# A change to a kernel

A Trainium2 kernel in raw Bass. Each change is traced through the code before it is run; then its result is given, and at the end why.

## The inputs

From the reference program:

~~~python
kernel_name = 'mk_audio_tower_d1_tok_audfeat4096_r4_a85da6'
~~~

The reference program's inputs, by name, type and shape:

~~~text
x: float32 [32, 750, 320]
L0_tok_w1: float32 [1024, 2560]
L0_tok_w2: float32 [1024, 512]
L0_tok_ln_pre_w: float32 [2560]
L0_tok_ln_post_w: float32 [1024]
L0_attn_wq_a: float32 [256, 1024]
L0_attn_q_a_ln_w: float32 [256]
L0_attn_wq_b: float32 [4096, 256]
L0_attn_wkv_a: float32 [128, 1024]
L0_attn_kv_a_ln_w: float32 [64]
L0_attn_wkv_b: float32 [6144, 64]
L0_attn_wo: float32 [1024, 4096]
L0_ffn_base_W: float32 [1024, 1024]
L0_ffn_base_b: float32 [1024]
L0_ffn_router_W: float32 [15, 1024]
L0_ffn_router_b: float32 [15]
L0_ffn_A: float32 [8, 16, 1024]
L0_ffn_B: float32 [8, 1024, 16]
L0_ffn_expert_map: int32 [15]
~~~

## The kernel

This version passes the check below. Parts that the changes do not touch are left out, as marked.

~~~python
import itertools
import math
from contextlib import ExitStack
import numpy as np
import concourse.bass as bass
from concourse import mybir
F32 = mybir.dt.float32
F32R = mybir.dt.float32r
BF16 = mybir.dt.bfloat16
I32 = mybir.dt.int32
ALU = mybir.AluOpType
ACT = mybir.ActivationFunctionType
AX = mybir.AxisListType
P = 128
BATCH, SEQ = 32, 94
TOK = BATCH * SEQ
TILES = -(-TOK // P)
TOKP = TILES * P
DIN = 2560
KIN = DIN // P
HID = 512
DM = 1024
KM = DM // P
QR, KR, RO = 256, 64, 64
NH = 32
PAIRS = NH // 2
# ... lines 27 to 29 left out
EXP, RANK = 8, 16
NR = 2 * EXP - 1
RMS_EPS, LN_EPS = 1e-6, 1e-5
SCALE = float((NOPE + RO) ** -0.5 * (0.1 * math.log(128.0) + 1.0) ** 2)
# ... lines 34 to 37 left out
def stage(k, m, d, unroll, n):
    place = (m - d) % unroll
# ... lines 40 to 44 left out
def first(item, n):
    return isinstance(item, int) and item < n
def run_steps(eng, n, depth, unroll, body, last=0, at=None):
# ... lines 48 to 62 left out
        self.eng, self.sem, self.per_step = eng, sem, per_step
# ... lines 64 to 89 left out
class Memory:
# ... lines 91 to 94 left out
    def sb(self, name, shape, dt=F32):
        return self.ctx.enter_context(self.nc.sbuf_tensor(f"{self.name}_{name}", shape, dt))
    def ps(self, name, shape, dt=F32):
        return self.ctx.enter_context(self.nc.psum_tensor(f"{self.name}_{name}", shape, dt))
    def sem(self, name):
        s = self.nc.alloc_semaphore(f"{self.name}_{name}")
        self.given.append(s)
        return s
    def clear(self):
        self.nc.clear_and_free_semaphores(self.given)
        self.nc.all_engine_barrier()
    def stored(self, name, n):
        return [Memory.whole.enter_context(self.nc.semaphore(f"{self.name}_{name}{i}")) for i in range(n)]
    def sems(self, name, n):
        return [self.sem(f"{name}{i}") for i in range(n)]
class Splitter:
    RING = 4
# ... lines 112 to 114 left out
        mem = Memory(nc, Memory.whole, "split")
# ... lines 116 to 122 left out
        part.of, part.raw, part.sources = self, raw, sources
        part.before, part.loads, part.ring = self.done, list(self.loads), len(raw)
# ... lines 125 to 129 left out
class WeightPieces:
# ... lines 131 to 139 left out
    def split_hi(self, act, n):
# ... lines 141 to 144 left out
        self.of.nc.scalar.activation(hi, self.at(n), ACT.Copy, **by).then_inc(self.of.hi_done, 1)
    def split_lo(self, dve, n):
# ... lines 147 to 149 left out
        if factor is None:
            ins = nc.vector.tensor_tensor(lo, self.at(n), hi, ALU.subtract)
        else:
            ins = nc.vector.scalar_tensor_tensor(lo, self.at(n), factor, hi, ALU.mult, ALU.subtract)
        ins.then_inc(self.of.lo_done, 1)
    def wait(self, eng, n):
        eng.wait_ge(self.of.lo_done, self.before + n + 1)
def three_pass(nc, outs, xhi, xlo, his, los, start, stop, onto=False):
    for x, ws, a, b in ((xlo, his, start, False), (xhi, los, False, False), (xhi, his, False, stop)):
# ... lines 159 to 166 stand in the diff
    link(nc.vector.tensor_scalar(yi, vi, 1, None, ALU.arith_shift_right))
    link(nc.vector.tensor_scalar(yi, yi, -1, 0x5F3759DF, ALU.mult, ALU.add))
    for _ in range(3):
        link(nc.vector.tensor_tensor(t, y, y, ALU.mult))
        link(nc.vector.tensor_tensor(t, t, w, ALU.mult))
        link(nc.vector.scalar_tensor_tensor(y, t, 1.5, y, ALU.add, ALU.mult))
class Product:
    def __init__(self, a, b, into, minus_a=False, minus_b=False):
        self.a, self.b, self.into = a, b, into
# ... lines 176 to 187 stand in the diff
]
class Slots:
    def __init__(self, n):
        self.n, self.at = n, []
# ... lines 192 to 195 left out
        return k % self.n
    def uses(self, k):
# ... lines 198 to 211 stand in the diff
        assert HID == 512
        s_hi = ow.hi + [mem.sb(f"s_hi{i}", [P, HID], F32R)[:] for i in range(len(ow.hi), NS)]
        s_lo = ow.lo + [mem.sb(f"s_lo{i}", [P, HID], F32R)[:] for i in range(len(ow.lo), NS)]
        t_hi = [mem.sb(f"t_hi{i}", [P, W], F32R) for i in range(NT)]
        t_lo = [mem.sb(f"t_lo{i}", [P, W], F32R) for i in range(NT)]
# ... lines 217 to 229 stand in the diff
        fac_in = mem.sem("fac_in")
        ident_in = mem.sem("ident_in")
        ones_set = mem.sem("ones_set")
        zero_set = mem.sem("zero_set")
        both_done = mem.sem("both_done")
# ... lines 235 to 240 left out
        sum_done = mem.sem("sum_done")
        s_hi_done = mem.sem("s_hi_done")
# ... lines 243 to 259 stand in the diff
            return s // (PAIR * KH), (s // KH) % PAIR, s % KH
        def cols(pr, half):
            a, w = TOKC[2 * pr + half]
            return slice(a, a + w)
        def width(pr):
            return TOKC[2 * pr][1]
        def is_sum(s):
            return len(SEVEN[place(s)[0]].b) == 2
        sums = [s for s in range(STEPS) if is_sum(s)]
        nth_sum = {s: n for n, s in enumerate(sums)}
# ... lines 270 to 276 stand in the diff
        x_of = {s: [raws.take(s) for _ in SEVEN[place(s)[0]].b] for s in range(STEPS)}
        w_slots = Slots(NWR)
# ... lines 279 to 285 stand in the diff
                begins[KH * (PAIR * (p - 1) + pr) + at] = KH * p + kk
        ends = {s + len(SEVEN[q // KH].a): q for s, q in begins.items()}
        sums_at = {s + 1: q for s, q in begins.items() if q in w_sums}
        last_of = {}
        for g in range(NI * PAIR):
            for mh, nh, how in SEVEN[g // PAIR].into:
# ... lines 292 to 315 stand in the diff
        def half(c, mh):
            a, w = TOKC[c]
            return c_t[:, MB * mh:MB * mh + MB, a:a + w]
        @block.sync
        def _(sp):
            def load_weights(q):
                p, kk = SEVEN[q // KH], q % KH
                for k, (mh, kh) in zip(w_of[q], p.a):
# ... lines 324 to 326 left out
                    sp.dma_start(w_raw[w_slots.slot(k)],
                                 d["w1"][:, KH * kh + kk, HID * mh:HID * mh + HID]).then_inc(w_in[w_slots.slot(k)], 16)
            def load_x(s):
                i, pr, kk = place(s)
                for k, (kh, nh) in zip(x_of[s], SEVEN[i].b):
                    old = raws.before(k)
                    if old is not None:
                        if is_sum(old):
                            sp.wait_ge(both_done, nth_sum[old] + 1)
# ... lines 336 to 339 left out
                    sp.dma_start(raw[raws.slot(k)][:, 0:width(pr)],
                                 d["x_f"][:, KH * kh + kk, cols(pr, nh)]).then_inc(raw_in[raws.slot(k)], 16)
            def store(c):
# ... lines 343 to 349 stand in the diff
                if s == 1:
                    sp.dma_start(ident[:], d["ident"]).then_inc(ident_in, 16)
# ... lines 352 to 355 left out
                if s == STEPS - KH:
                    sp.wait_ge(s_lo_done, NI * KH)
                    sp.wait_ge(rate_made, len(TOKC))
# ... lines 359 to 384 stand in the diff
                if is_sum(s):
                    n = nth_sum[s]
                    for k in x_of[s]:
                        pool.wait_ge(raw_in[raws.slot(k)], 16 * raws.uses(k))
                    if n >= 2:
                        pool.wait_ge(lo_done, sums[n - 2] + 1)
                    a, b = (raw[raws.slot(k)][:, 0:w] for k in x_of[s])
                    nc.gpsimd.tensor_tensor(both[n % 2][:, 0:w], a, b, SEVEN[i].op_b).then_inc(both_done, 1)
                if s in sums_at:
                    weights_sum(sums_at[s])
                if s in by_pool:
# ... lines 396 to 400 left out
                    if n > 0 and by_pool[n - 1] != s - 1 or i == 2:
                        pool.wait_ge(sq_added, sum(1 for x in by_dve if x < s))
# ... lines 403 to 405 left out
        def _(act):
            act.wait_ge(fac_in, 16)
            def first_piece(q):
                p, kk = SEVEN[q // KH], q % KH
# ... lines 410 to 419 left out
            def free_slot(q):
                if q >= NS:
                    i, kk = (q - NS) // KH, (q - NS) % KH
# ... lines 423 to 429 left out
            for s in range(STEPS):
                i, pr, kk = place(s)
# ... lines 432 to 434 left out
                if is_sum(s):
                    act.wait_ge(both_done, nth_sum[s] + 1)
                    src = both[nth_sum[s] % 2][:, 0:w]
                else:
                    k = x_of[s][0]
                    act.wait_ge(raw_in[raws.slot(k)], 16 * raws.uses(k))
                    src = raw[raws.slot(k)][:, 0:w]
                if s >= NT:
                    act.wait_ge(used, s - NT + 1)
                nc.scalar.activation(t_hi[s % NT][:, 0:w], src, ACT.Copy).then_inc(hi_done, 1)
                if s in squared:
# ... lines 446 to 450 left out
                    else:
                        dst = sq[sq_of[s]][:, 0:w]
                        if adders.index(s) >= 2:
                            old = adders[adders.index(s) - 2]
                            if old in by_dve:
                                act.wait_ge(sq_added, by_dve.index(old) + 1)
                            else:
                                act.wait_ge(sq_pooled, by_pool.index(old) + 1)
                    nc.scalar.activation(dst, raw[raws.slot(k)][:, 0:w], ACT.Square).then_inc(sq_done, 1)
                if s in begins:
                    first_piece(begins[s])
# ... lines 462 to 472 stand in the diff
                    act.wait_ge(gate_scaled, nth_gate[c] + 1)
                    nc.scalar.activation(half(c, HIGH), half(c, HIGH), ACT.Silu).then_inc(silu_done, 1)
        @block.vector
        def _(dve):
            link = Link(dve, link_sem, 12)
            dve.wait_ge(fac_in, 16)
            def weights_lo(q):
                p, kk = SEVEN[q // KH], q % KH
                dve.wait_ge(s_hi_done, q + 1)
                if len(p.a) == 1:
                    k = w_of[q][0]
                    at = KH * p.a[0][1] + kk
                    ins = nc.vector.scalar_tensor_tensor(s_lo[q % NS], w_raw[w_slots.slot(k)], fac[:, at:at + 1],
                                                         s_hi[q % NS], ALU.mult, ALU.subtract)
                else:
                    ins = nc.vector.tensor_tensor(s_lo[q % NS], w_raw[w_slots.slot(w_of[q][0])], s_hi[q % NS],
                                                  ALU.subtract)
                ins.then_inc(s_lo_done, 1)
            def take(g, m):
                i, pr = g // PAIR, g % PAIR
                w = width(pr)
                if g == NI * PAIR - 1:
                    dve.wait_ge(last_made, m + 1)
                else:
                    dve.wait_ge(used, KH * g + KH)
# ... lines 498 to 520 stand in the diff
                i, pr, kk = place(s)
                w = width(pr)
                g = s // KH
# ... lines 524 to 526 left out
                if is_sum(s):
                    src = both[nth_sum[s] % 2][:, 0:w]
                else:
                    src = raw[raws.slot(x_of[s][0])][:, 0:w]
                nc.vector.tensor_tensor(t_lo[s % NT][:, 0:w], src, t_hi[s % NT][:, 0:w], ALU.subtract).then_inc(lo_done, 1)
                if s in by_dve:
# ... lines 533 to 537 left out
                    if n > 0 and by_dve[n - 1] != s - 1:
                        dve.wait_ge(sq_pooled, sum(1 for x in by_pool if x < s))
                    acc = ssq[:, cols(pr, nh)]
# ... lines 541 to 572 stand in the diff
            a, w = TOKC[4]
            for m in range(MB):
                take(g - 1, m)
                dve.wait_ge(taken, 4 * (g - 1) + m + 1)
                nc.vector.tensor_tensor(c_t[:, m, a:a + w], c_t[:, m, a:a + w], c_t[:, MB + m, a:a + w],
# ... lines 578 to 626 stand in the diff
                        pe.wait_ge(lo_done, s + 1)
                    th, tl = t_hi[s % NT][:, 0:w], t_lo[s % NT][:, 0:w]
                    o = ps[(NI * PAIR - 1) % 2][m][:, 0:w]
                    sh, sl = (x[q % NS][:, P * m:P * m + P] for x in (s_hi, s_lo))
                    nc.tensor.matmul(o, sh, tl, start=False, stop=False)
                    nc.tensor.matmul(o, sl, th, start=False, stop=False)
# ... lines 633 to 650 stand in the diff
        NG = 6
        g_hi = [mem.sb(f"g_hi{i}", [P, 4, P], F32R) for i in range(NG)]
        g_lo = [mem.sb(f"g_lo{i}", [P, 4, P], F32R) for i in range(NG)]
        junk = mem.sb("junk", [P, DM], BF16)
        junk_a = mem.sb("junk_a", [P, QR + KR], BF16)
        ms = [mem.sb(f"ms{i}", [P, 3]) for i in range(2)]
        root = [mem.sb(f"root{i}", [P, 4]) for i in range(2)]
# ... lines 658 to 664 stand in the diff
        turns = [mem.sb(f"turns{i}", [P, 2, RO]) for i in range(2)]
        by_cos = mem.sb("by_cos", [P, RO])
        by_sin = mem.sb("by_sin", [P, RO])
        wqn = [mem.sb(f"wqn{i}", [P, QR]) for i in range(2)]
        wk = [mem.sb(f"wk{i}", [P, KR]) for i in range(2)]
        wqp = [mem.sb(f"wqp{i}", [P, 2, P]) for i in range(2)]
# ... lines 671 to 676 stand in the diff
        ws.into([(w2_hi[:, n, :], w2_lo[:, n, :], None) for n in range(4)])
        ps_y = [mem.ps(f"ps_y{i}", [P, DM]) for i in range(2)]
        ps_a = [mem.ps(f"ps_a{i}", [P, 512]) for i in range(2)]
        ps_d = mem.ps("ps_d", [P, 512])
        ps_f = mem.ps("ps_f", [P, 512])
        eps = mem.sb("eps", [P, 1])
        eps_set = mem.sem("eps_set")
        const_in = mem.sem("const_in")
        g_in = mem.sems("g_in", 2)
        ghi_done = mem.sem("ghi_done")
        glo_done = mem.sem("glo_done")
        y_made = mem.sem("y_made")
        ysq_done = mem.sem("ysq_done")
        yroot_done = mem.sem("yroot_done")
# ... lines 691 to 697 left out
        ones_set = mem.sem("ones_set")
# ... lines 699 to 723 left out
        link_sem = mem.sem("link")
# ... lines 725 to 731 left out
        assert PAIRS == TILES // U * len(FOLD)
        def fold(k, m, at=D_F):
            s = stage(k, m, at, U, TILES)
            if s is None or s[1] not in FOLD:
                return None
            f = FOLD[s[1]]
# ... lines 738 to 752 stand in the diff
                s = stage(k, m, D_A, U, TILES)
                if s is not None:
# ... lines 755 to 759 left out
                if s is not None:
# ... lines 761 to 766 left out
                    if first(p, 1):
                        ws.wait(sp, NW - 1)
# ... lines 769 to 828 left out
        def _(act):
# ... lines 830 to 832 left out
            def spread():
                act.wait_ge(const_in, 64)
                for n in range(KM):
                    act.wait_ge(centred, n + 1)
                    nc.scalar.activation(wa[:, n, :], wa[:, n, :], ACT.Copy,
                                         scale=post_col[:, n:n + 1]).then_inc(wp_done, 1)
            def fold_hi():
                for j in range(4):
                    act.wait_ge(wga_made, j + 1)
                    if j + 2 < 4:
                        act.dma_start(w2n[j % 2], d["w2n"][:, j + 2]).then_inc(w2n_in[j % 2], 16)
                    nc.scalar.activation(wga_hi[:, j, :], ps_a[j % 2][:, 0:W], ACT.Copy).then_inc(wga_hi_done, 1)
            def fold_half(f, n):
# ... lines 846 to 849 left out
                nc.scalar.activation(wv_out[b][:, 512 * n:512 * n + 512], ps_f[:], ACT.Copy).then_inc(f_out, 1)
            def body(k, m):
                s = stage(k, m, 0, U, TILES)
                if s is not None:
# ... lines 854 to 863 stand in the diff
                f = fold(k, m)
                if f is not None:
# ... lines 866 to 871 left out
                    for c in range(2):
                        last = nc.scalar.activation(wq_out[b][:, c, 0:P], ps_f[:, P * c:P * c + P], ACT.Copy,
# ... lines 874 to 878 left out
                if s is not None:
# ... lines 880 to 885 left out
                        act.wait_ge(norm_done, t - 1)
                    act.wait_ge(z_done, t + 1)
# ... lines 888 to 894 stand in the diff
                    act.wait_ge(r_done, t + 1)
                    if not first(t, 2):
                        act.wait_ge(y_stored[b], 16 * nth(kb, u) - 16)
                    nc.scalar.activation(y[b], z[:], ACT.Copy, scale=vec[b][:, 1:2]).then_inc(y_done, 1)
                    act.wait_ge(yvar_done, t + 1)
                    nc.scalar.activation(root[b][:, 3:4], vec[b][:, 6:7], ACT.Sqrt).then_inc(yvroot_done, 1)
# ... lines 901 to 922 left out
                if s is not None:
# ... lines 924 to 928 left out
                    nc.scalar.activation(k_t[:, cols], ps_d[:, 2 * P:3 * P], ACT.Copy).then_inc(qhi_done, 1)
            run_steps(act, TILES, DEPTH, U, body)
        @block.vector
        def _(dve):
            link = Link(dve, link_sem, 19)
            def centre():
                dve.wait_ge(mean_made, 1)
                for n in range(KM):
                    nc.vector.tensor_tensor(wa[:, n, :], wa[:, n, :], ps_d[:, 0:W], ALU.subtract).then_inc(centred, 1)
            def fold_lo():
                for j in range(4):
                    dve.wait_ge(wga_hi_done, j + 1)
                    nc.vector.tensor_tensor(wga_lo[:, j, :], ps_a[j % 2][:, 0:W], wga_hi[:, j, :],
                                            ALU.subtract).then_inc(wga_lo_done, 1)
            def body(k, m):
                s = stage(k, m, 0, U, TILES)
                if s is not None:
                    t, u, kb = s
# ... lines 947 to 953 stand in the diff
                            ws.split_lo(dve, n)
                if isinstance(k, int) and k == 0 and m == CENTRE_AT:
                    centre()
                s = stage(k, m, D_Y, U, TILES)
                if s is not None:
# ... lines 959 to 968 left out
                    nc.vector.bn_stats(bn[:, 0:6], z[:, 0:512])
                    link(nc.vector.bn_stats(bn[:, 6:12], z[:, 512:1024]))
# ... lines 971 to 977 stand in the diff
                    link.settle()
                    link(nc.vector.bn_aggr(v[:, 4:6], bn[:]))
                    link(nc.vector.scalar_tensor_tensor(v[:, 3:4], v[:, 1:2], v[:, 1:2], v[:, 5:6], ALU.mult, ALU.mult))
                    nc.vector.tensor_scalar(v[:, 6:7], v[:, 3:4], LN_EPS, None, ALU.add).then_inc(yvar_done, 1)
                    dve.wait_ge(yvroot_done, t + 1)
                    nc.vector.tensor_scalar(v[:, 15:16], v[:, 6:7], -0.5, None, ALU.mult)
                    link(nc.vector.reciprocal(v[:, 7:8], root[b][:, 3:4]))
# ... lines 985 to 1024 left out
        def _(pe):
# ... lines 1026 to 1063 left out
            def body(k, m):
# ... lines 1065 to 1105 left out
                if s is not None:
# ... lines 1107 to 1112 left out
                    for j in range(3):
                        last = nc.tensor.transpose(ps_d[:, P * j:P * j + P], qk[u % 2][:, P * j:P * j + P], ident[:])
                    last.then_inc(qk_turned, 1)
            run_steps(pe, TILES, DEPTH, U, body)
# ... lines 1117 to 1131 stand in the diff
        swapped = mem.sb("swapped", [P, GT])
        by_sin = mem.sb("by_sin", [P, GT])
        top = mem.sb("top", [P, 8])
        bias = [mem.sb(f"bias{i}", [P, 8]) for i in range(2)]
# ... lines 1136 to 1142 left out
        zero = mem.sb("zero", [P, PAIRS, TOKP - TOK])
# ... lines 1144 to 1292 left out
        def _(act):
# ... lines 1294 to 1304 left out
            def body(k, m):
# ... lines 1306 to 1333 left out
                if s is not None:
                    j, u, kb = s
                    act.wait_ge(bias_done, j + 1)
                    for h in range(2):
                        for b in range(GB):
                            n = GB * h + b
                            part = slice(SEQ * b, SEQ * b + SEQ)
                            last = nc.scalar.activation(prob[u % NPR][0:SEQ, h, part], prob[u % NPR][0:SEQ, h, part], ACT.Exp,
                                                        bias=bias[u % 2][0:SEQ, n:n + 1], scale=SCALE,
# ... lines 1343 to 1456 left out
class OutWeights:
    SLOTS, EARLY, KB = 14, 8, 8
    def __init__(self, nc, mem, ring, source):
        self.nc, self.source = nc, source
        self.raw = [r[:, 512 * i:512 * i + 512] for r in ring for i in range(2)]
# ... lines 1462 to 1469 left out
        self.used = mem.sem("used")
        self.total = self.KB * len(OUT_SEVEN)
        taken, turn = [[] for _ in self.raw], itertools.cycle(range(len(self.raw)))
# ... lines 1473 to 1480 left out
        self.sums = [q for q in range(self.total) if len(self.of[q]) == 2]
# ... lines 1482 to 1484 left out
    def at(self, q, n=0):
# ... lines 1486 to 1534 left out
class OutRaw:
    SLOTS, PAIR = 8, TILES // 2
    def __init__(self, nc, mem, source):
        self.nc, self.source = nc, source
        self.all = mem.sb("raw", [P, self.SLOTS, 512])
        self.raw = [self.all[:, i, :].rearrange("p (k n) -> p k n", n=P) for i in range(self.SLOTS)]
        self.raw_in = mem.sems("raw_in", self.SLOTS)
        self.both_done = mem.sem("both_done")
# ... lines 1543 to 1546 left out
        self.sums = [s for s in range(self.steps) if len(self.of[s]) == 2]
    def place(self, s):
        return s // (2 * self.PAIR), s // 2 % self.PAIR, s % 2
# ... lines 1550 to 1553 left out
    def at(self, s, n=0):
# ... lines 1555 to 1559 left out
        i, pr, half = self.place(s)
# ... lines 1561 to 1571 left out
    Product([(0, 0)], [(0, 1), (1, 1)], [(0, 1, ADD), (1, 1, ADD)], minus_b=True),
    Product([(1, 1)], [(1, 0), (0, 0)], [(0, 0, ADD), (1, 0, ADD)], minus_b=True),
    Product([(1, 0), (1, 1)], [(0, 0)], [(1, 0, ADD), (1, 1, SUB_)]),
    Product([(0, 0), (1, 1)], [(0, 0), (1, 1)], [(0, 0, ADD), (1, 1, ADD)]),
    Product([(1, 0), (0, 0)], [(0, 0), (0, 1)], [(1, 1, ADD)], minus_a=True),
    Product([(0, 0), (0, 1)], [(1, 1)], [(0, 0, SUB_), (0, 1, ADD)]),
    Product([(0, 1), (1, 1)], [(1, 0), (1, 1)], [(0, 0, ADD)], minus_a=True),
]
def attn_out(nc, d, ow, ox, wf, tiles, h_in):
    NT, NB = 5, 8
    with ExitStack() as ctx:
        mem = Memory(nc, ctx, "out")
        ow.more(mem)
        c_t = tiles + [mem.sb(f"c_t{i}", [P, DM])[:] for i in range(len(tiles), TILES)]
        t_hi = [mem.sb(f"t_hi{i}", [P, 4, P], F32R) for i in range(NT)]
        t_lo = [mem.sb(f"t_lo{i}", [P, 4, P], F32R) for i in range(NT)]
        ps = [mem.ps(f"ps{i}", [P, 512]) for i in range(NB)]
        y_in = mem.sems("y_in", 4)
        hi_done = mem.sem("hi_done")
        taken = mem.sem("taken")
        h_stored = mem.sem("h_stored")
        block = ctx.enter_context(nc.Block())
        STEPS, PAIR, KB = ox.steps, ox.PAIR, ow.KB
# ... lines 1595 to 1602 left out
        for at, qs in splits.items():
            loads.setdefault(max(0, at - 3), []).extend(qs)
        adds = {}
        for at, qs in splits.items():
# ... lines 1607 to 1662 left out
        def _(dve):
            def take(g):
# ... lines 1665 to 1670 left out
                for mh, nh, how in OUT_SEVEN[i].into:
                    c = c_t[ox.tile(mh, pr)][:, 512 * nh:512 * nh + 512]
                    ins = nc.vector.tensor_tensor(c, c, ps[g % NB][:], ALU.add if how == ADD else ALU.subtract)
# ... lines 1674 to 1685 left out
        def _(pe):
            for s in range(STEPS):
                i, pr, half = ox.place(s)
# ... lines 1689 to 1692 left out
                for j in range(4):
                    kk = 4 * half + j
# ... lines 1695 to 1703 left out
FW = DM + ER + NR + 1
# ... lines 1705 to 1707 left out
def ffn(nc, d, wf, h, h_in, ident):
    with ExitStack() as ctx:
        mem = Memory(nc, ctx, "ffn")
        w_hi = mem.sb("w_hi", [P, KM, FW], F32R)
        w_lo = mem.sb("w_lo", [P, KM, FW], F32R)
# ... lines 1713 to 1716 left out
        bias = mem.sb("bias", [P, DM])
# ... lines 1718 to 1722 left out
        place = mem.sb("place", [P, EXP, NR])
# ... lines 1724 to 1732 left out
        pr = mem.sb("pr", [P, NR])
# ... lines 1734 to 1761 left out
        link_sem = mem.sem("link")
# ... lines 1763 to 1767 left out
        def nth(kb, u, per):
            return kb * (U // per) + u // per + 1
# ... lines 1770 to 1839 left out
        def _(dve):
            link = Link(dve, link_sem, INV_SQRT_LINKS + 4 + 11)
            table_link = Link(dve, table_sem, 0)
            def body(k, m):
                s = stage(k, m, D_L, U, TILES)
                if s is not None:
                    t, u, kb = s
                    ps = ps_o[u % 2][2]
# ... lines 1848 to 1986 left out
def build(nc, d):
    with ExitStack() as ctx:
        Memory.whole = ctx
        mem = Memory(nc, ctx, "all")
        ident = mem.sb("ident", [P, P])
        split = Splitter(nc)
        shared = Memory(nc, ctx, "shared")
        ring = [shared.sb(f"ring{i}", [P, FW]) for i in range(split.RING)]
        k_t = shared.sb("k_t", [P, TOKP])
        h = [k_t[:, DM * i:DM * i + DM] for i in range(3)]
        h_in = shared.sems("h_in", 3)
        with ExitStack() as early:
            mem = Memory(nc, early, "early")
            ow = OutWeights(nc, mem, ring, d["wvo"])
# ... lines 2001 to 2012 stand in the diff
        ffn(nc, d, wf, h, h_in, ident)
def rope_tables():
# ... lines 2015 to 2018 left out
    hi = high + 0.001 if low == high else float(high)
# ... lines 2020 to 2099 left out
~~~

## The check

Each version is built for the chip and then run in the instruction-level simulator with its race detector on. The run must end, and the outputs must be finite and agree with the reference within bounds. A version can fail by a data race, a semaphore race, a deadlock, NaN or inf, wrong values, a read of memory that it has not written, or a refusal by the build. The simulator fills memory that was never written with NaN and refuses most reads of bytes that still belong to an earlier tile.

## Change 1, to the kernel above

~~~diff
--- before.py
+++ after.py
@@ -159,8 +159,9 @@
         for o, w in zip(outs, ws):
             last = nc.tensor.matmul(o, x, w, start=a, stop=b, skip_group_check=onto)
     return last
-TOKC = [(0, 502), (502, 502), (1004, 502), (1506, 502), (2008, 500), (2508, 500)]
-SUB = 126
+G_STORES = 10
+TOKC = [(0, 512), (512, 512), (1024, 512), (1536, 512), (2048, 480), (2528, 480)]
+RT = 512
 def inv_sqrt_wide(nc, link, v, w, y, t):
     vi, yi = v.bitcast(I32), y.bitcast(I32)
     nc.vector.tensor_scalar(w, v, -0.5, None, ALU.mult)
@@ -176,12 +177,12 @@
         self.op_a = ALU.subtract if minus_a else ALU.add
         self.op_b = ALU.subtract if minus_b else ALU.add
 LOW, HIGH = 0, 1
-SET, NEG, ADD, SUB_, FROM = "set", "neg", "add", "sub", "from"
+SET, ADD, SUB_, FROM = "set", "add", "sub", "from"
 SEVEN = [
     Product([(0, 0)], [(0, 1), (1, 1)], [(0, 1, SET)], minus_b=True),
-    Product([(1, 0), (1, 1)], [(0, 0)], [(1, 0, SET), (1, 1, FROM)]),
-    Product([(0, 0), (0, 1)], [(1, 1)], [(0, 1, ADD), (0, 0, NEG)]),
-    Product([(1, 1)], [(1, 0), (0, 0)], [(1, 0, ADD), (0, 0, ADD)], minus_b=True),
+    Product([(1, 1)], [(1, 0), (0, 0)], [(1, 0, SET), (0, 0, SET)], minus_b=True),
+    Product([(1, 0), (1, 1)], [(0, 0)], [(1, 0, ADD), (1, 1, FROM)]),
+    Product([(0, 0), (0, 1)], [(1, 1)], [(0, 1, ADD), (0, 0, SUB_)]),
     Product([(0, 0), (1, 1)], [(0, 0), (1, 1)], [(0, 0, ADD), (1, 1, ADD)]),
     Product([(1, 0), (0, 0)], [(0, 0), (0, 1)], [(1, 1, ADD)], minus_a=True),
     Product([(0, 1), (1, 1)], [(1, 0), (1, 1)], [(0, 0, ADD)], minus_a=True),
@@ -198,14 +199,15 @@
         return k // self.n + 1
     def before(self, k):
         return self.at[k - self.n] if k >= self.n else None
-def tok_up(nc, d, ident, ring, k_t, ow, ox, ws, wa_in):
+def tok_up(nc, d, ident, ring, k_t, ow, ox, ws, wa_in, own, g_early, g_stored):
     KH = KIN // 2
     PAIR = 3
     NI = len(SEVEN)
     STEPS = NI * PAIR * KH
     MB = 4
-    W = 502
+    W = 512
     NS, NT, NR, NWR = KH + 1, 5, 6, 6
+    TAIL = 2
     with ExitStack() as ctx:
         mem = Memory(nc, ctx, "up")
         c_t = mem.sb("c_t", [P, 2 * MB, TOK])
@@ -217,13 +219,13 @@
         raw = [ox.all[:, i, 0:W] for i in range(NR)]
         both = [ox.all[:, NR + i, 0:W] for i in range(2)]
         w_raw = ow.raw[0:NWR]
-        ssq = k_t[:, 0:TOK]
-        sq = [x[:, 0:4 * SUB] for x in ow.raw[NWR:NWR + 2]]
-        fac = mem.sb("fac", [P, KIN])
-        ones = mem.sb("ones", [P, P])
-        zero = mem.sb("zero", [P, 4, TOKP - TOK])
-        r = mem.sb("r", [P, 24])
-        var = mem.sb("var", [P, 3, 24])
+        ssq = k_t
+        sq = ow.raw[NWR:NWR + 2]
+        spare = [x[:, 2 * HID:] for x in ring]
+        ones = spare[0][:, 0:P]
+        zero = spare[1][:, 0:TOKP - TOK]
+        r, fac = spare[2][:, 0:TILES], spare[2][:, 32:32 + KIN]
+        var = spare[3][:, 0:3 * TILES].rearrange("p (n t) -> p n t", t=TILES)
         ps = [[mem.ps(f"ps{i}_{m}", [P, 512]) for m in range(MB)] for i in range(2)]
         raw_in = mem.sems("raw_in", NR)
         w_in = mem.sems("w_in", NWR)
@@ -243,17 +245,14 @@
         s_lo_done = mem.sem("s_lo_done")
         used = mem.sem("used")
         last_made = mem.sem("last_made")
+        own_done = mem.sem("own_done")
         taken = mem.sem("taken")
-        stat_made = mem.sem("stat_made")
-        stat_taken = mem.sem("stat_taken")
         diag_done = mem.sem("diag_done")
         rate_made = mem.sem("rate_made")
         rate_taken = mem.sem("rate_taken")
         gate_scaled = mem.sem("gate_scaled")
         silu_done = mem.sem("silu_done")
-        rate_done = mem.sem("rate_done")
         g_done = mem.sem("g_done")
-        g_stored = mem.sem("g_stored")
         link_sem = mem.sem("link")
         block = ctx.enter_context(nc.Block())
         def place(s):
@@ -270,7 +269,7 @@
         squared = [s for s in range(STEPS) if place(s)[0] < 4]
         first_in = [s for s in squared if place(s)[2] == 0 and place(s)[0] < 2]
         adders = [s for s in squared if s not in first_in]
-        by_pool = [s for s in adders if not is_sum(s) or place(s)[:2] == (3, 1)]
+        by_pool = [s for s in adders if not is_sum(s)]
         by_dve = [s for s in adders if s not in by_pool]
         sq_of = {s: n % 2 for n, s in enumerate(adders)}
         raws = Slots(NR)
@@ -279,7 +278,7 @@
         w_of = {q: [w_slots.take(q) for _ in SEVEN[q // KH].a] for q in range(NI * KH)}
         w_sums = [q for q in range(NI * KH) if len(SEVEN[q // KH].a) == 2]
         nth_w_sum = {q: n for n, q in enumerate(w_sums)}
-        FILL = [(2, 1), (2, 6), (2, 7), (2, 8), (2, 9), (3, 1), (3, 2), (3, 3), (3, 6), (3, 7)]
+        FILL = [(1, 9), (2, 4), (2, 6), (2, 7), (2, 8), (2, 9), (3, 1), (3, 2), (3, 3), (3, 4)]
         begins = {kk - 1: kk for kk in range(1, KH)}
         for p in range(1, NI):
             for kk, (pr, at) in enumerate(FILL):
@@ -292,24 +291,24 @@
                 last_of[(g % PAIR, mh, nh)] = g
         def group(i, pr):
             return i * PAIR + pr
-        STAT_AT = group(4, 1)
-        RATE_AT = {group(4, 2): (0, 1), group(5, 0): (2, 3), group(5, 1): (4, 5)}
-        GATE_FIRST, GATE_LAST, VALUE = {}, {}, {}
+        STAT_AT, PER = KH * group(4, 2), MB
+        assert W - width(2) >= TILES
+        STATS = ps[group(4, 2) % 2][0][:, width(2):width(2) + TILES]
+        RATE_AT = {group(5, 1): (0, 1), group(5, 2): (2, 3), group(6, 0): (4, 5)}
+        GATE_FIRST, VALUE = {}, {}
         for pr in range(PAIR):
-            GATE_FIRST[KH * group(5, pr + 1) + 0] = 2 * pr
-            GATE_LAST[KH * group(5, pr + 1) + 4] = 2 * pr
-            GATE_FIRST[KH * group(5, pr + 2) + 1] = 2 * pr + 1
-            GATE_LAST[KH * group(5, pr + 2) + 5] = 2 * pr + 1
+            GATE_FIRST[KH * group(5, pr + 2) + 0] = 2 * pr
+            GATE_FIRST[KH * group(5, pr + 2) + 3] = 2 * pr + 1
             VALUE[KH * group(5, pr + 2) + 8] = 2 * pr + 1
             if pr < 2:
                 VALUE[KH * group(6, pr + 1) + 9] = 2 * pr
         gates = sorted(GATE_FIRST, key=lambda s: s)
         nth_gate = {GATE_FIRST[s]: n for n, s in enumerate(gates)}
-        lasts = sorted(GATE_LAST)
-        nth_last = {GATE_LAST[s]: n for n, s in enumerate(lasts)}
         values = sorted(VALUE)
         nth_value = {VALUE[s]: n for n, s in enumerate(values)}
         STORE = {s + 8: VALUE[s] for s in values}
+        def rates(c):
+            return -(-sum(TOKC[c]) // RT)
         def rate(c):
             a, w = TOKC[c]
             return ssq[:, a:a + w].unsqueeze(1).broadcast_to((P, MB, w))
@@ -343,7 +342,7 @@
                 a, w = TOKC[c]
                 sp.wait_ge(g_done, nth_value[c] + 1)
                 sp.dma_start(d["g_t"][:, :, a:a + w], half(c, LOW)).then_inc(g_stored, 16)
-            sp.dma_start(fac[:], d["pre_ln"]).then_inc(fac_in, 16)
+            sp.dma_start(fac, d["pre_ln"]).then_inc(fac_in, 16)
             load_weights(0)
             for s in range(STEPS):
                 load_x(s)
@@ -359,26 +358,33 @@
                     for n in range(4):
                         ws.load(sp, n)
                 if s == STEPS - 5:
-                    sp.wait_ge(rate_done, len(TOKC))
+                    sp.wait_ge(gate_scaled, len(TOKC))
                     sp.dma_start(k_t[:].rearrange("p (n w) -> p n w", n=KM), d["wa"]).then_inc(wa_in, 16)
             for s in sorted(STORE):
                 if s >= STEPS:
                     store(STORE[s])
             sp.wait_ge(zero_set, 1)
-            sp.dma_start(d["g_t"][:, :, TOK:TOKP], zero[:]).then_inc(g_stored, 16)
+            sp.dma_start(d["g_t"][:, :, TOK:TOKP],
+                         zero.unsqueeze(1).broadcast_to((P, 4, TOKP - TOK))).then_inc(g_stored, 16)
+            sp.wait_ge(g_done, nth_value[0] + 1)
+            sp.wait_ge(both_done, len(sums) - 2)
+            for t in range(2):
+                sp.dma_start(ox.raw[t], c_t[:, 0:MB, P * t:P * t + P]).then_inc(g_early[t], 16)
             a, w = TOKC[4]
             for m in range(MB):
                 sp.wait_ge(g_done, len(values) + m + 1)
                 sp.dma_start(d["g_t"][:, m, a:a + w], c_t[:, m, a:a + w]).then_inc(g_stored, 16)
-            sp.wait_ge(g_stored, 16 * (len(values) + 1 + MB))
+            for t in range(2):
+                sp.wait_ge(g_early[t], 16)
         @block.gpsimd
         def _(pool):
             def weights_sum(q):
                 a, b = (w_raw[w_slots.slot(k)] for k in w_of[q])
                 pool.wait_ge(scaled, 2 * nth_w_sum[q] + 2)
                 nc.gpsimd.tensor_tensor(a, a, b, SEVEN[q // KH].op_a).then_inc(sum_done, 1)
-            nc.gpsimd.memset(ones[:], 1.0).then_inc(ones_set, 1)
-            nc.gpsimd.memset(zero[:], 0.0).then_inc(zero_set, 1)
+            nc.gpsimd.memset(ssq[:, TOK:TOKP], float(DIN // P)).then_inc(ones_set, 1)
+            nc.gpsimd.memset(ones, 1.0).then_inc(ones_set, 1)
+            nc.gpsimd.memset(zero, 0.0).then_inc(zero_set, 1)
             for s in range(STEPS):
                 i, pr, kk = place(s)
                 w = width(pr)
@@ -462,11 +468,8 @@
                 g = s // KH
                 if g in RATE_AT and kk == 4:
                     for n, c in enumerate(RATE_AT[g]):
-                        a, wc = TOKC[c]
                         act.wait_ge(rate_made, c + 1)
-                        bank = ps[g % 2][2 + n]
-                        nc.scalar.activation(ssq[:, a:a + 3 * SUB], bank[:, 0:3 * SUB], ACT.Copy).then_inc(rate_taken, 1)
-                        nc.scalar.activation(ssq[:, a + 3 * SUB:a + wc], bank[:, 7 * SUB - wc:4 * SUB],
+                        nc.scalar.activation(ssq[:, RT * c:RT * c + RT], ps[g % 2][2 + n][:],
                                              ACT.Copy).then_inc(rate_taken, 1)
                 if s - 2 in GATE_FIRST:
                     c = GATE_FIRST[s - 2]
@@ -498,23 +501,21 @@
                 src = ps[g % 2][m][:, 0:w]
                 for mh, nh, how in SEVEN[i].into:
                     c = c_t[:, MB * mh + m, cols(pr, nh)]
-                    if how != SET and how != NEG:
+                    if how != SET:
                         dve.wait_ge(taken, 4 * (g - PAIR) + m + 1)
                     if how == SET:
                         ins = nc.vector.tensor_copy(c, src)
-                    elif how == NEG:
-                        ins = nc.vector.tensor_scalar(c, src, -1.0, None, ALU.mult)
                     elif how == FROM:
                         ins = nc.vector.tensor_tensor(c, c_t[:, MB * 0 + m, cols(pr, nh)], src, ALU.subtract)
                     else:
-                        ins = nc.vector.tensor_tensor(c, c, src, ALU.add)
+                        ins = nc.vector.tensor_tensor(c, c, src, ALU.add if how == ADD else ALU.subtract)
                 ins.then_inc(taken, 1)
             def diagonal(c):
                 if c >= 2:
                     dve.wait_ge(rate_made, c - 1)
-                nc.vector.tensor_tensor(sq[c % 2][0:SUB].rearrange("p (j n) -> p j n", j=4),
-                                        ident[0:SUB, 0:SUB].unsqueeze(1).broadcast_to((SUB, 4, SUB)),
-                                        r[0:SUB, 4 * c:4 * c + 4].unsqueeze(2).broadcast_to((SUB, 4, SUB)),
+                nc.vector.tensor_tensor(sq[c % 2].rearrange("p (j n) -> p j n", j=4),
+                                        ident[:].unsqueeze(1).broadcast_to((P, 4, P)),
+                                        r[:, 4 * c:4 * c + 4].unsqueeze(2).broadcast_to((P, 4, P)),
                                         ALU.mult).then_inc(diag_done, 1)
             weights_lo(0)
             for s in range(STEPS):
@@ -541,32 +542,27 @@
                     nc.vector.tensor_tensor(acc, acc, sq[sq_of[s]][:, 0:w], ALU.add).then_inc(sq_added, 1)
                 if g > 0 and 5 <= kk < 5 + MB:
                     take(g - 1, kk - 5)
-                if g == STAT_AT and kk == 4:
-                    dve.wait_ge(stat_made, 1)
+                if s == STAT_AT + KH + 4:
+                    dve.wait_ge(used, STAT_AT + KH)
                     link.step(0)
-                    link(nc.vector.tensor_scalar(var[0:SUB, 0, :], ps[g % 2][3][0:SUB, 0:24], 1.0 / DIN, RMS_EPS, ALU.mult,
-                                                 ALU.add))
-                    dve.sem_inc(stat_taken, 1)
-                    inv_sqrt_wide(nc, link, var[0:SUB, 0, :], var[0:SUB, 1, :], r[0:SUB, :], var[0:SUB, 2, :])
+                    link(nc.vector.tensor_scalar(var[:, 0, :], STATS, 1.0 / DIN, RMS_EPS, ALU.mult, ALU.add))
+                    inv_sqrt_wide(nc, link, var[:, 0, :], var[:, 1, :], r, var[:, 2, :])
                     link.fill()
+                    nc.vector.tensor_scalar(own, var[:, 0, :], RMS_EPS, None, ALU.mult).then_inc(own_done, 1)
                     dve.wait_ge(ident_in, 16)
                     for c in range(2):
                         diagonal(c)
-                if g in (group(4, 2), group(5, 0)) and kk == 9:
+                if g in (group(5, 1), group(5, 2)) and kk == 9:
                     for c in RATE_AT[g + 1]:
                         diagonal(c)
                 if s in GATE_FIRST:
                     c = GATE_FIRST[s]
-                    dve.wait_ge(rate_taken, 2 * c + 2)
+                    dve.wait_ge(rate_taken, rates(c))
                     dve.wait_ge(taken, 4 * last_of[(c // 2, HIGH, c % 2)] + 4)
                     nc.vector.tensor_tensor(half(c, HIGH), half(c, HIGH), rate(c), ALU.mult).then_inc(gate_scaled, 1)
-                if s in GATE_LAST:
-                    c = GATE_LAST[s]
-                    dve.wait_ge(silu_done, nth_gate[c] + 1)
-                    nc.vector.tensor_tensor(half(c, HIGH), half(c, HIGH), rate(c), ALU.mult).then_inc(rate_done, 1)
                 if s in VALUE:
                     c = VALUE[s]
-                    dve.wait_ge(rate_done, nth_last[c] + 1)
+                    dve.wait_ge(silu_done, nth_gate[c] + 1)
                     dve.wait_ge(taken, 4 * last_of[(c // 2, LOW, c % 2)] + 4)
                     nc.vector.tensor_tensor(half(c, LOW), half(c, LOW), half(c, HIGH), ALU.mult).then_inc(g_done, 1)
             g = NI * PAIR
@@ -578,49 +574,45 @@
                                         ALU.mult).then_inc(g_done, 1)
         @block.tensor
         def _(pe):
-            pe.wait_ge(ones_set, 1)
+            pe.wait_ge(ones_set, 2)
             for s in range(STEPS):
                 i, pr, kk = place(s)
                 w = width(pr)
                 g = s // KH
                 q = KH * i + kk
-                if g == STAT_AT and kk == 0:
-                    pe.wait_ge(taken, 4 * (g - 2) + 4)
+                if s == STAT_AT:
                     pe.wait_ge(sq_added, len(by_dve))
                     pe.wait_ge(sq_pooled, len(by_pool))
-                    for c, (a, wc) in enumerate(TOKC):
-                        for j in range(4):
-                            at = a + (SUB * j if j < 3 else wc - SUB)
-                            last = nc.tensor.matmul(ps[g % 2][3][0:SUB, 4 * c + j:4 * c + j + 1], ssq[:, at:at + SUB],
-                                                    ones[:, 0:1], start=True, stop=True)
-                    last.then_inc(stat_made, 1)
                 if g in RATE_AT and kk == 0:
                     pe.wait_ge(taken, 4 * (g - 2) + 4)
                     for n, c in enumerate(RATE_AT[g]):
                         pe.wait_ge(diag_done, c + 1)
-                        nc.tensor.matmul(ps[g % 2][2 + n][:, 0:4 * SUB], ones[0:SUB, :], sq[c % 2][0:SUB],
-                                         start=True, stop=True).then_inc(rate_made, 1)
+                        nc.tensor.matmul(ps[g % 2][2 + n][:], ones, sq[c % 2], start=True,
+                                         stop=True).then_inc(rate_made, 1)
                 pe.wait_ge(lo_done, s + 1)
                 if pr == 0:
                     pe.wait_ge(s_lo_done, q + 1)
-                if s == STEPS - NT:
+                if s == STEPS - TAIL:
                     break
                 th, tl = t_hi[s % NT][:, 0:w], t_lo[s % NT][:, 0:w]
                 for m in range(MB):
                     if kk == 0 and g >= 2:
                         pe.wait_ge(taken, 4 * (g - 2) + m + 1)
-                    if kk == 0 and g == STAT_AT and m == 3:
-                        pe.wait_ge(stat_taken, 1)
                     if kk == 0 and g in RATE_AT and m >= 2:
-                        pe.wait_ge(rate_taken, 2 * RATE_AT[g][m - 2] + 2)
+                        pe.wait_ge(rate_taken, RATE_AT[g][m - 2] + 1)
                     o = ps[g % 2][m][:, 0:w]
                     sh, sl = (x[q % NS][:, P * m:P * m + P] for x in (s_hi, s_lo))
                     nc.tensor.matmul(o, sh, tl, start=(kk == 0), stop=False)
                     nc.tensor.matmul(o, sl, th, start=False, stop=False)
                     last = nc.tensor.matmul(o, sh, th, start=False, stop=(kk == KH - 1))
-                last.then_inc(used, 1)
+                    t = PER * (s - STAT_AT) + m
+                    if m == MB - 1:
+                        last.then_inc(used, 1)
+                    if 0 <= t < TILES:
+                        nc.tensor.matmul(STATS[:, t:t + 1], ssq[:, P * t:P * t + P], ones[:, 0:1], start=False,
+                                         stop=True, skip_group_check=True)
             for m in range(MB):
-                for s in range(STEPS - NT, STEPS):
+                for s in range(STEPS - TAIL, STEPS):
                     i, pr, kk = place(s)
                     w, q = width(pr), KH * i + kk
                     if m == 0:
@@ -633,18 +625,17 @@
                     last = nc.tensor.matmul(o, sh, th, start=False, stop=(kk == KH - 1))
                 last.then_inc(last_made, 1)
     return mem
-def tok_down(nc, d, ring, ident, qn_hi, qn_lo, k_t, ow, ox, ws, wa_in):
+def tok_down(nc, d, ring, ident, qn_hi, qn_lo, k_t, ow, ox, ws, wa_in, own, g_early, g_stored):
     W = QR + KR + RO
     with ExitStack() as ctx:
         mem = Memory(nc, ctx, "down")
         w2_hi, w2_lo = (x[:].rearrange("p (n c) w -> p n (c w)", c=2) for x in (ow.first_hi, ow.first_lo))
         assert KM * W == TOKP
         wa = k_t[:].rearrange("p (n w) -> p n w", n=KM)
-        w2n = [ox.all[:, 2 * i:2 * i + 2, :].rearrange("p c (n w) -> p (c n) w", w=P) for i in range(2)]
+        w2n = [ox.all[:, 4 + 2 * i:6 + 2 * i, :].rearrange("p c (n w) -> p (c n) w", w=P) for i in range(2)]
         wga_hi = mem.sb("wga_hi", [P, 4, W], F32R)
         wga_lo = mem.sb("wga_lo", [P, 4, W], F32R)
         mean_of = mem.sb("mean_of", [P, P])
-        post_col = mem.sb("post_col", [P, KM])
         post = mem.sb("post", [P, DM])
         kvw = mem.sb("kvw", [P, KR])
         g_raw = [mem.sb(f"g_raw{i}", [P, 4, P]) for i in range(2)]
@@ -658,7 +649,7 @@
         vec = [mem.sb(f"vec{i}", [P, 16]) for i in range(2)]
         bn = mem.sb("bn", [P, 12])
         z = mem.sb("z", [P, DM])
-        y = [ox.all[:, 4 + 2 * i:6 + 2 * i, :].rearrange("p c w -> p (c w)") for i in range(2)]
+        y = [ox.all[:, 2 * i:2 * i + 2, :].rearrange("p c w -> p (c w)") for i in range(2)]
         norm = [mem.sb(f"norm{i}", [P, 2]) for i in range(3)]
         qk = [mem.sb(f"qk{i}", [P, W]) for i in range(2)]
         kr = [mem.sb(f"kr{i}", [P, RO]) for i in range(2)]
@@ -671,6 +662,7 @@
         wv = [mem.sb(f"wv{i}", [P, 2, KR]) for i in range(2)]
         wo = [[ring[2 * i + h][:, 0:DM] for h in range(2)] for i in range(2)]
         qln = mem.sb("qln", [P, 2])
+        post_col = mem.sb("post_col", [P, KM])
         wq_out = [mem.sb(f"wq_out{i}", [P, 2, 2 * P]) for i in range(2)]
         wv_out = [mem.sb(f"wv_out{i}", [P, DM]) for i in range(2)]
         NW = 4
@@ -738,15 +730,20 @@
             return s[2] * len(FOLD) + f, f % 2, s[2] * (len(FOLD) // 2) + f // 2
         def nth(kb, u):
             return kb * (U // 2) + u // 2 + 1
+        def g_of(t, u):
+            return ox.raw[t] if first(t, 2) else g_raw[u % 2][:]
         @block.sync
         def _(sp):
             def body(k, m):
                 s = stage(k, m, 0, U, TILES)
                 if s is not None:
                     t, u, kb = s
+                    if not first(t, 4):
+                        sp.wait_ge(glo_done, t - 1)
                     if not first(t, 2):
-                        sp.wait_ge(glo_done, t - 1)
-                    sp.dma_start(g_raw[u % 2][:], d["g_t"][:, :, bass.ts(t, P)]).then_inc(g_in[u % 2], 16)
+                        if first(t, 3):
+                            sp.wait_ge(g_stored, 16 * G_STORES)
+                        sp.dma_start(g_raw[u % 2][:], d["g_t"][:, :, bass.ts(t, P)]).then_inc(g_in[u % 2], 16)
                     if first(t, 1):
                         for dst, name in ((post, "post_ln"), (kvw, "kv_ln"), (qln, "q_ln"), (post_col, "post_col")):
                             sp.dma_start(dst[:], d[name]).then_inc(const_in, 16)
@@ -854,10 +851,13 @@
                     t, u, kb = s
                     if first(t, 1):
                         ws.split_hi(act, 0)
-                    act.wait_ge(g_in[u % 2], 16 * nth(kb, u))
+                    if first(t, 2):
+                        act.wait_ge(g_early[t], 16)
+                    else:
+                        act.wait_ge(g_in[u % 2], 16 * nth(kb, u) - 16)
                     if not first(t, NG):
                         act.wait_ge(a_made, t - NG + 1)
-                    nc.scalar.activation(g_hi[u][:], g_raw[u % 2][:], ACT.Copy).then_inc(ghi_done, 1)
+                    nc.scalar.activation(g_hi[u][:], g_of(t, u), ACT.Copy).then_inc(ghi_done, 1)
                     if first(t, 1):
                         for n in range(1, NW):
                             ws.split_hi(act, n)
@@ -888,7 +888,8 @@
                     nc.scalar.activation(junk[:], ps_y[b][:], ACT.Square, scale=DM ** -0.5,
                                          accum_out=ms[b][:, 0:1]).then_inc(ysq_done, 1)
                     act.wait_ge(ysq_done, t + 1)
-                    nc.scalar.activation(root[b][:, 0:1], ms[b][:, 0:1], ACT.Sqrt, bias=eps[:, 0:1]).then_inc(yroot_done, 1)
+                    nc.scalar.activation(root[b][:, 0:1], ms[b][:, 0:1], ACT.Sqrt,
+                                         bias=own[:, bass.ds(t, 1)]).then_inc(yroot_done, 1)
                 if f is not None:
                     fold_half(f, 0)
                 if s is not None:
@@ -947,7 +948,7 @@
                     if first(t, 1):
                         ws.split_lo(dve, 0)
                     dve.wait_ge(ghi_done, t + 1)
-                    nc.vector.tensor_tensor(g_lo[u][:], g_raw[u % 2][:], g_hi[u][:],
+                    nc.vector.tensor_tensor(g_lo[u][:], g_of(t, u), g_hi[u][:],
                                             ALU.subtract).then_inc(glo_done, 1)
                     if first(t, 1):
                         for n in range(1, NW):
@@ -971,7 +972,7 @@
                     dve.wait_ge(yroot_done, t + 1)
                     if not first(t, 2):
                         dve.wait_ge(yvroot_done, t - 1)
-                    nc.vector.tensor_scalar(v[:, 0:1], ms[b][:, 0:1], RMS_EPS, -0.5, ALU.add, ALU.mult)
+                    nc.vector.tensor_scalar(v[:, 0:1], ms[b][:, 0:1], own[:, bass.ds(t, 1)], -0.5, ALU.add, ALU.mult)
                     link(nc.vector.reciprocal(v[:, 1:2], root[b][:, 0:1]))
                     newton(nc, link, v[:, 0:1], v[:, 1:2], v[:, 2:3])
                     dve.sem_inc(r_done, 1)
@@ -1117,15 +1118,15 @@
 def attention(nc, d, ow, ox, ident, qn_hi, qn_lo, k_t):
     with ExitStack() as ctx:
         mem = Memory(nc, ctx, "attn")
+        w_raw = [mem.sb(f"w_raw{i}", [P, 2, 2 * P]) for i in range(2)]
+        w_hi = [mem.sb(f"w_hi{i}", [P, 2, 2 * P], F32R) for i in range(2)]
+        w_lo = [mem.sb(f"w_lo{i}", [P, 2, 2 * P], F32R) for i in range(2)]
         cos = mem.sb("cos", [P, GT])
         sin = mem.sb("sin", [P, GT])
         k_tb = mem.sb("k_tb", [P, TOK])
         v = mem.sb("v", [P, BATCH, KR])
         mask = mem.sb("mask", [P, SEQ])
         swap = [p ^ 1 for p in range(32)]
-        w_raw = [mem.sb(f"w_raw{i}", [P, 2, 2 * P]) for i in range(2)]
-        w_hi = [mem.sb(f"w_hi{i}", [P, 2, 2 * P], F32R) for i in range(2)]
-        w_lo = [mem.sb(f"w_lo{i}", [P, 2, 2 * P], F32R) for i in range(2)]
         q_a = [mem.sb(f"q_a{i}", [P, GT]) for i in range(2)]
         q_b = [mem.sb(f"q_b{i}", [P, GT]) for i in range(2)]
         by_cos = mem.sb("by_cos", [P, GT])
@@ -2001,12 +2002,15 @@
             ox = OutRaw(nc, mem, d["o_t"])
             ws = split.pieces(ring, [d["w2"][:, n, :] for n in range(4)])
             wa_in = shared.sem("wa_in")
-            tok_up(nc, d, ident, ring, k_t, ow, ox, ws, wa_in).clear()
+            g_early = shared.sems("g_early", 2)
+            g_stored = shared.sem("g_stored")
+            own = ring[2][:, 2 * HID + 64:2 * HID + 64 + TILES]
+            tok_up(nc, d, ident, ring, k_t, ow, ox, ws, wa_in, own, g_early, g_stored).clear()
             with ExitStack() as kept:
                 mem = Memory(nc, kept, "kept")
                 qn_hi = mem.sb("qn_hi", [P, 2, TOKP], F32R)
                 qn_lo = mem.sb("qn_lo", [P, 2, TOKP], F32R)
-                tok_down(nc, d, ring, ident, qn_hi, qn_lo, k_t, ow, ox, ws, wa_in)
+                tok_down(nc, d, ring, ident, qn_hi, qn_lo, k_t, ow, ox, ws, wa_in, own, g_early, g_stored)
                 attention(nc, d, ow, ox, ident, qn_hi, qn_lo, k_t)
             wf = split.pieces(ring, [d["wf"][:, n, :] for n in range(KM)] + [d["lora_b"][:, 0, :]])
             attn_out(nc, d, ow, ox, wf, h, h_in)
~~~

### Trace

1. Hunks in order.
- `G_STORES = 10`; `TOKC` becomes 4×512 and 2×480; `RT = 512`.
- `SEVEN` reordered; `NEG` gone, `SUB_` used.
- `tok_up` takes `own`, `g_early`, `g_stored`; `W = 512`, `TAIL = 2`.
- `ones`, `zero`, `r`, `fac`, `var` move into `ring` columns from 1024; `ssq = k_t`.
- Semaphores: `own_done` added; `stat_made`, `stat_taken`, `rate_done` gone.
- `by_pool`, `FILL`, `STAT_AT`, `STATS`, `RATE_AT`, `GATE_FIRST` altered; `GATE_LAST` gone.
- SP: broadcast `zero` store, early copies into `ox.raw[t]`, final `g_stored` wait removed.
- Pool: memset of `ssq[:, TOK:TOKP]`.
- ACT: one rate copy per chunk.
- DVE: `take`, `diagonal`, statistics, `own`, gate and value.
- PE: statistic matmuls with `start=False`, tail of 2.
- `tok_down`: `w2n` and `y` swap slots; `g_of`; `own` replaces eps.
- `attention`: allocation order. `build`: new shared semaphores, `own`.

2. Numbers: TOK 3008, TILES 24, TOKP 3072, KH 10, STEPS 210. `place(s)` gives i = s//30, g = s//10.

3. Does the new `SEVEN` sum correctly? M0 = A00(B01−B11), M1 = A11(B10−B00), M2 = (A10+A11)B00, M3 = (A00+A01)B11. C01 = M0+M3, C10 = M1+M2, C00 = M1−M3+M4+M6. `FROM` reads `c_t[:, MB * 0 + m, cols(pr, nh)]` at i=2, when C01 still holds M0 (M3 arrives at i=3), so C11 = M0−M2+M4+M5. These are Strassen's four sums. The PSUM input is one per instruction.

4. Squares. `squared` is i<4, s<120. i=0 covers (0,1),(1,1); i=1 covers (1,0),(0,0); i=2 (0,0); i=3 (1,1). Which operand `k` is squared sits in lines 446 to 450, left out. The printed test `or i == 2` makes Pool's first adds follow DVE's: DVE adds for i=0,1 (54), Pool for i=2,3 (60). At s=61 the unchanged test fires through `i == 2`. At s=60, n=0: `n > 0 and ... or i == 2` parses as `(...) or i == 2`, so it waits `sq_added` ≥ 54, which closes the hand-over.

5. Statistic matmuls. `STAT_AT` = 140, g=14, pr=2, width 480. `STATS` is `ps[0][0][:, 480:504]`. At s=140, m=0 the matmul with `start=True` writes columns 0:480 of that bank; the Trainium skill, "PSUM — Partial Sum Buffer", states that it clears the bits of the whole bank, and that a later matmul without the flag overwrites where the bit is clear. t = 4(s−140)+m runs 0..23 over s=140..145, each column written once, all after that clear. Inputs: `sq_added`, `sq_pooled` waits at s=140; columns 3008:3072 come from the memset, the first of two increments under `ones_set` ≥ 2. Padding gives 20·128/2560 = 1, finite.

6. Can DVE read `STATS` too early or too late? It reads at s=154 after `used` ≥ 150, the increment on the last matmul of s=149; the PSUM page states that matmuls complete in program order, so t=23 at s=145 is done. PE next writes that bank at s=160, m=0, after `taken` ≥ 57, which is `take(14, 0)` at DVE step 155, later on DVE's queue than the read. The rate matmuls of g=16 use banks 2 and 3 after `taken` ≥ 60. Both sides are closed.

7. Rates. `diagonal(0),(1)` at s=154; `rate_made` 1,2 at s=160; `diagonal(2),(3)` at s=169 wait 1,2; `diagonal(4),(5)` at 179 wait 3,4. ACT copies at s=164, 174, 184. `rates(c)` = 1,2,3,4,5,6 (2528/512→5, 3008/512→6). `GATE_FIRST`: 170→0, 173→1, 180→2, 183→3, 190→4, 193→5; each follows its copy. PE waits `rate_taken` at kk=0, m≥2 while ACT copies at kk=4: ACT step 164 needs `used` ≥ 160, given by s=159, so no cycle. The overwrite of `ssq` follows `rate_made`, behind the statistic reads on PE.

8. Values. `VALUE`: 178→1, 188→3, 198→5, 199→0, 209→2. `nth_gate[c]` = c; silu for c is at ACT step gate+2. c=1 at 178 needs `taken` ≥ 4·12+4; c=0 at 199 needs 4·18+4 = 76, reached at step 198. c=2 at 209 needs 80, step 208. Chunk 4 in the tail multiplies by HIGH with no printed `silu_done` wait, but step 198 already waited `silu_done` ≥ 6 on DVE. The dropped second rate multiply is balanced by `own` = var·eps: y/r normalised with eps/r² equals the original.

9. `g_stored` count: 5 value stores, 1 zero store, 4 tail stores = 10, so 160 is the full total and unambiguous. `tok_down` waits it at t=2 only; t=3 and later follow on SP's own stream. `g_in` uses start at t=2, `nth` = 2, wait 32−16 = 16. `glo_done` ≥ t−1 from t=4 frees `g_raw[0]` from t=2.

10. Early copies: is `ox.raw[t]`, which is `raw[0]`, `raw[1]`, free? Loads: i=0,1 give 120, i=2,3 give 60, i=4..6 give 180; 360 loads. Last users: slots 0,1 are k=354,355, step 207; steps 208, 209 hold slots 2..5. Step 207 is a sum, read by Pool. `len(sums)` = 150; step 207 is sum 147, increment 148 = `len(sums) - 2`. The wait matches exactly. The source, chunk 0, is covered by `g_done` ≥ `nth_value[0] + 1` = 4.

11. Reuse in `tok_down`: `y[0]` is slots 0,1 of `ox.all`, the bytes of `ox.raw[0..1]`. DVE reads them for `g_lo` at t=0,1; ACT writes `y[0]` after `r_done` ≥ 1, raised by DVE at a later stage. This holds if `D_Y` ≥ 1; `D_Y` is left out. `w2n` moves to slots 4..7, last used before the barrier in `clear()`.

12. What does removing `sp.wait_ge(g_stored, ...)` free? The four tail stores read `c_t[:, m, 2048:2528]`, the zero store reads `ring[1][:, 1024:1088]`, and the five value stores (the last is chunk 2, STORE 217) read `c_t`. SP now waits only `g_early`. The Trainium skill, "DMA: Bandwidth & Descriptors", states that completion is not FIFO per issuing engine, and the tail stores are issued after the early copies anyway. The barrier stops no DMA. `c_t` leaves scope and its bytes go to `qn_hi`, `qn_lo` (24 KiB each) and the `down` buffers.

13. Which writes land on those bytes before 160 is seen? If `c_t` and `qn_hi` share a base, rows of 12032 bytes put LOW rows 0..3 in bytes 0..48128, inside `qn_hi`+`qn_lo` (49152 bytes). Buffers written early (`post`, `g_hi`) then fall on HIGH rows, which no store reads. `qn_hi` is written late by ACT and `qn_lo` after it by DVE; ACT's stage 0 at t=2 waits `g_in` ≥ 16, from a DMA issued after the 160 wait; whether the first `qn` write comes after that depends on the stage depths, left out, though it sits several dependent stages behind. `wo` writes `ring[..][:, 0:DM]`, clear of `zero`, `own` (1088:1112), `r` (1024:1048), `fac` (1056:1076). `FW` exceeds 1024 by `ER + 16`; `ER` is left out, and `ones` needs 128 columns.

14. `own`: written on DVE after `link.fill()`; `own_done` has no printed waiter. Readers are in the next block, after the barrier; DVE's later semaphore increments follow it in queue order. `own[:, bass.ds(t, 1)]` is a [P,1] fp32 SBUF pointer for bias and scalar, legal on both engines; the Trainium skill does not say how a loop-register offset is built.

15. The zero store has source [P,4,64] with step 0 in the middle; a repeating source is allowed, destination elements are distinct.

16. Weighing. No wait is short and no cycle appears. The riskiest access is the tail stores reading `c_t` across the barrier, closed by `sp.wait_ge(g_stored, 16 * G_STORES)` through `g_in`; next come `y[0]` over `ox.raw` and the dynamic `own` operand. A pass is the likelier result, with a data race as the main alternative.

Verdict before the run: it passes the check (chance of passing: 62 in 100).

### Result

The version passed the check. It also gave the right result on a Trainium2 chip.

## Why change 1 passed

A near version failed with a data race:

~~~text
PsumBankConflict: PSUM bank conflict (core 0): DVE READ(up_ps0_0) and the earlier PE WRITE(up_ps0_0) both use PSUM bank 0, partitions 0-31, and nothing orders them: the earlier instruction is PE instruction #1791 and engine DVE is only synchronized with PE instructions through #1776.
Prior Instruction I-6697 :  PE Matmult out=[dt.float32@up_ps0_0_set:[[512, 128], [1, 480]]] in=[dt.float32r@up_t_hi2_set:[[512, 128], [1, 480]], dt.float32r@early_s_hi_set+1536:[[4096, 128], [1, 128]]] start_tensor_calc=False stop_tensor_calc=False tile_size=(128, 128) tile_position=(0, 0) 
[cut]
~~~

From that version to this one (the hunks that bear on the fault; 4 others are left out):

~~~diff
--- before.py
+++ after.py
@@ -545,9 +543,8 @@
                 if g > 0 and 5 <= kk < 5 + MB:
                     take(g - 1, kk - 5)
-                if s == STAT_AT + 9:
-                    dve.wait_ge(stat_made, 1)
+                if s == STAT_AT + KH + 4:
+                    dve.wait_ge(used, STAT_AT + KH)
                     link.step(0)
                     link(nc.vector.tensor_scalar(var[:, 0, :], STATS, 1.0 / DIN, RMS_EPS, ALU.mult, ALU.add))
-                    dve.sem_inc(stat_taken, 1)
                     inv_sqrt_wide(nc, link, var[:, 0, :], var[:, 1, :], r, var[:, 2, :])
                     link.fill()
@@ -615,8 +610,6 @@
                         last.then_inc(used, 1)
                     if 0 <= t < TILES:
-                        stat = nc.tensor.matmul(STATS[:, t:t + 1], ssq[:, P * t:P * t + P], ones[:, 0:1], start=False,
-                                                stop=True, skip_group_check=True)
-                        if t == TILES - 1:
-                            stat.then_inc(stat_made, 1)
+                        nc.tensor.matmul(STATS[:, t:t + 1], ssq[:, P * t:P * t + P], ones[:, 0:1], start=False,
+                                         stop=True, skip_group_check=True)
             for m in range(MB):
                 for s in range(STEPS - TAIL, STEPS):
~~~

The weak place is DVE's read of `STATS`, columns 480:504 of `ps[0][0]`, the bank whose columns 0:480 group 14 accumulates over steps 140 to 149. The rule comes from the Trainium skill, "PSUM — Partial Sum Buffer": two engines on one bank and quadrant collide even at different addresses. The message applies the same rule.

The near version read at `s == STAT_AT + 9` after `stat_made`, raised at t=23, step 145. The statistics were ready, but steps 146 to 149 still wrote the bank. The message names a PE write of 480 columns from `up_t_hi2` and `early_s_hi`. That is likely the third matmul of m=0 at step 147 (147 % 5 = 2): twelve matmuls of step 146 plus three give 15, the gap from #1776 to #1791. The DVE read is the `tensor_scalar` on `STATS`: the only other printed DVE reader of group 14's results in that bank, `take(14, 0)`, first waits for `used` to reach 150.

Here `dve.wait_ge(used, STAT_AT + KH)` waits for 150, the increment on the last matmul of step 149, so the whole group has finished. PE returns to the bank at step 160 only after `taken` reaches 57, raised by `take(14, 0)` at DVE step 155, behind the read at step 154. The near version on a chip: not run.

The trace in hindsight. Step 6 decided it, with the right waits (150 and 57), but justified the first only by "t=23 at s=145 is done". That alone was the near version's condition; the wait matters because steps 146 to 149 write the same bank. Step 16 ranked another access as riskiest.

Step 8 is false in "c=1 at 178 needs `taken` ≥ 4·12+4": block (0, 1) is last written at i=3, g=9, so the wait is 40.

Steps 4, 11 and 13 rested on left-out lines, step 13 also on a guessed base for `c_t`. The result settles that `FW` holds `ones`, that the `bass.ds` pointer operands build, and that no race was flagged on `y[0]` or the tail stores.

To carry over. When a small result is packed into spare columns of a PSUM bank that a matmul group is still accumulating, check that the reader waits for the last PE write to that bank, not merely for the write of its own columns, and that PE's next write there waits for the reader.
